# Tail of the second layer norm: last-tile statistics, paired output tiles, and the order of the statistics matmuls

A Trainium2 kernel in raw Bass for eight cores, reviewed for correctness before it was run.

## The reference

~~~python
import numpy as np
import jax
import jax.numpy as jnp
def _softmax(x, axis=-1):
    return jax.nn.softmax(x, axis=axis)
def _gelu(x):
    return jax.nn.gelu(x, approximate=True)
def _silu(x):
    return jax.nn.silu(x)
def _sigmoid(x):
    return jax.nn.sigmoid(x)
def _layernorm(x, axis=-1, eps=1e-5):
    m = jnp.mean(x, axis=axis, keepdims=True)
    v = jnp.var(x, axis=axis, keepdims=True)
    return (x - m) / jnp.sqrt(v + eps)
def _scatter_add(tgt, idx, src, axis=0):
    return tgt.at[idx].add(src)
def _segment_sum(src, seg, n):
    return jax.ops.segment_sum(src, seg, n)
kernel_name = 'mk_seq_postln_d1_jaxref_1024_9ee564'
def setup_inputs(seed: int = 0):
    np.random.seed(seed)
    _w = jnp.asarray
    def _L0_attn_setup():
        import jax, jax.numpy as jnp
        import numpy as np
        D_MODEL, N_HEADS = (1024, 16)
        D_H = D_MODEL // N_HEADS
        D_HR = D_H // 2
        D_LATENT = 256
        THETA = 10000.0
        def rope(x, theta=THETA):
            S, d = (x.shape[-2], x.shape[-1])
            inv = theta ** (-jnp.arange(0, d, 2, dtype=jnp.float32) / d)
            ang = jnp.arange(S, dtype=jnp.float32)[:, None] * inv
            cos, sin = (jnp.cos(ang), jnp.sin(ang))
            x1, x2 = (x[..., 0::2], x[..., 1::2])
            r1 = x1 * cos - x2 * sin
            r2 = x1 * sin + x2 * cos
            return jnp.stack([r1, r2], axis=-1).reshape(x.shape)
        key = jax.random.key(seed)
        ks = jax.random.split(key, 9)
        s = lambda fan_in: 1.0 / np.sqrt(fan_in)
        return {'x': jax.random.normal(ks[0], (4, 2048, D_MODEL), jnp.float32), 'W_DQ': jax.random.normal(ks[1], (D_MODEL, D_LATENT), jnp.float32) * s(D_MODEL), 'W_UQ': jax.random.normal(ks[2], (D_LATENT, N_HEADS * D_H), jnp.float32) * s(D_LATENT), 'W_QR': jax.random.normal(ks[3], (D_LATENT, N_HEADS * D_HR), jnp.float32) * s(D_LATENT), 'W_DKV': jax.random.normal(ks[4], (D_MODEL, D_LATENT), jnp.float32) * s(D_MODEL), 'W_UK': jax.random.normal(ks[5], (D_LATENT, N_HEADS * D_H), jnp.float32) * s(D_LATENT), 'W_UV': jax.random.normal(ks[6], (D_LATENT, N_HEADS * D_H), jnp.float32) * s(D_LATENT), 'W_KR': jax.random.normal(ks[7], (D_MODEL, D_HR), jnp.float32) * s(D_MODEL), 'W_O': jax.random.normal(ks[8], (N_HEADS * D_H, D_MODEL), jnp.float32) * s(N_HEADS * D_H)}
    _L0_attn_in = _L0_attn_setup()
    def _L0_ffn_setup():
        import jax, jax.numpy as jnp
        import numpy as np
        BITS = 8
        LORA_RANK = 16
        LORA_ALPHA = 32
        SCALING = LORA_ALPHA / LORA_RANK
        def fake_quant_weight(w, bits=BITS):
            qmax = 2.0 ** (bits - 1) - 1
            scale = jnp.max(jnp.abs(w)) / qmax
            wq = jnp.clip(jnp.round(w / scale), -qmax - 1, qmax) * scale
            return w + jax.lax.stop_gradient(wq - w)
        def qat_lora_linear(x, W, b, A, B):
            Wq = fake_quant_weight(W)
            base = jnp.einsum('bsi,oi->bso', x, Wq) + b
            lora = jnp.einsum('bsr,or->bso', jnp.einsum('bsi,ri->bsr', x, A), B)
            return base + SCALING * lora
        key = jax.random.key(seed)
        ks = jax.random.split(key, 9)
        d, f = (1024, 4096)
        s_in = 1.0 / np.sqrt(d)
        s_ff = 1.0 / np.sqrt(f)
        return {'hidden_states': jax.random.normal(ks[0], (4, 2048, d), jnp.float32), 'W_fc': jax.random.normal(ks[1], (f, d), jnp.float32) * s_in, 'b_fc': jnp.zeros((f,), jnp.float32), 'A_fc': jax.random.normal(ks[2], (LORA_RANK, d), jnp.float32) * s_in, 'B_fc': jnp.zeros((f, LORA_RANK), jnp.float32), 'W_proj': jax.random.normal(ks[3], (d, f), jnp.float32) * s_ff, 'b_proj': jnp.zeros((d,), jnp.float32), 'A_proj': jax.random.normal(ks[4], (LORA_RANK, f), jnp.float32) * s_ff, 'B_proj': jnp.zeros((d, LORA_RANK), jnp.float32)}
    _L0_ffn_in = _L0_ffn_setup()
    _d = {
        "L0_attn_x": _L0_attn_in["x"],
        "L0_attn_W_DQ": _L0_attn_in["W_DQ"],
        "L0_attn_W_UQ": _L0_attn_in["W_UQ"],
        "L0_attn_W_QR": _L0_attn_in["W_QR"],
        "L0_attn_W_DKV": _L0_attn_in["W_DKV"],
        "L0_attn_W_UK": _L0_attn_in["W_UK"],
        "L0_attn_W_UV": _L0_attn_in["W_UV"],
        "L0_attn_W_KR": _L0_attn_in["W_KR"],
        "L0_attn_W_O": _L0_attn_in["W_O"],
        "L0_ffn_W_fc": _L0_ffn_in["W_fc"],
        "L0_ffn_b_fc": _L0_ffn_in["b_fc"],
        "L0_ffn_A_fc": _L0_ffn_in["A_fc"],
        "L0_ffn_B_fc": _L0_ffn_in["B_fc"],
        "L0_ffn_W_proj": _L0_ffn_in["W_proj"],
        "L0_ffn_b_proj": _L0_ffn_in["b_proj"],
        "L0_ffn_A_proj": _L0_ffn_in["A_proj"],
        "L0_ffn_B_proj": _L0_ffn_in["B_proj"],
    }
    _x0 = _d["L0_attn_x"]
    _d["L0_attn_x"] = jax.random.normal(jax.random.fold_in(jax.random.key(seed), 1), (8, 2048, 1024), dtype=_x0.dtype)
    del _x0
    return _d
def reference(L0_attn_x, L0_attn_W_DQ, L0_attn_W_UQ, L0_attn_W_QR, L0_attn_W_DKV, L0_attn_W_UK, L0_attn_W_UV, L0_attn_W_KR, L0_attn_W_O, L0_ffn_W_fc, L0_ffn_b_fc, L0_ffn_A_fc, L0_ffn_B_fc, L0_ffn_W_proj, L0_ffn_b_proj, L0_ffn_A_proj, L0_ffn_B_proj):
    def _L0_attn_ref(x, W_DQ, W_UQ, W_QR, W_DKV, W_UK, W_UV, W_KR, W_O):
        import jax, jax.numpy as jnp
        import numpy as np
        D_MODEL, N_HEADS = (1024, 16)
        D_H = D_MODEL // N_HEADS
        D_HR = D_H // 2
        D_LATENT = 256
        THETA = 10000.0
        def rope(x, theta=THETA):
            S, d = (x.shape[-2], x.shape[-1])
            inv = theta ** (-jnp.arange(0, d, 2, dtype=jnp.float32) / d)
            ang = jnp.arange(S, dtype=jnp.float32)[:, None] * inv
            cos, sin = (jnp.cos(ang), jnp.sin(ang))
            x1, x2 = (x[..., 0::2], x[..., 1::2])
            r1 = x1 * cos - x2 * sin
            r2 = x1 * sin + x2 * cos
            return jnp.stack([r1, r2], axis=-1).reshape(x.shape)
        B, S, _ = x.shape
        d_qk = D_H + D_HR
        c_q = x @ W_DQ
        Qc = (c_q @ W_UQ).reshape(B, S, N_HEADS, D_H).transpose(0, 2, 1, 3)
        Qr = (c_q @ W_QR).reshape(B, S, N_HEADS, D_HR).transpose(0, 2, 1, 3)
        Qr = rope(Qr)
        c_kv = x @ W_DKV
        Kc = (c_kv @ W_UK).reshape(B, S, N_HEADS, D_H).transpose(0, 2, 1, 3)
        Kr = rope((x @ W_KR)[:, None, :, :])
        Kr = jnp.broadcast_to(Kr, (B, N_HEADS, S, D_HR))
        V = (c_kv @ W_UV).reshape(B, S, N_HEADS, D_H).transpose(0, 2, 1, 3)
        Q = jnp.concatenate([Qc, Qr], axis=-1)
        K = jnp.concatenate([Kc, Kr], axis=-1)
        scores = jnp.einsum('bhqd,bhkd->bhqk', Q, K)
        scores = jnp.clip(scores, -80.0, 80.0)
        causal = jnp.tril(jnp.ones((S, S), dtype=bool))
        scores = jnp.where(causal, scores, -jnp.inf)
        weights = jax.nn.softmax(scores / jnp.sqrt(jnp.float32(d_qk)), axis=-1)
        attn = jnp.einsum('bhqk,bhkd->bhqd', weights, V)
        attn = attn.transpose(0, 2, 1, 3).reshape(B, S, N_HEADS * D_H)
        return attn @ W_O
    def _L0_ffn_ref(hidden_states, W_fc, b_fc, A_fc, B_fc, W_proj, b_proj, A_proj, B_proj):
        import jax, jax.numpy as jnp
        import numpy as np
        BITS = 8
        LORA_RANK = 16
        LORA_ALPHA = 32
        SCALING = LORA_ALPHA / LORA_RANK
        def fake_quant_weight(w, bits=BITS):
            qmax = 2.0 ** (bits - 1) - 1
            scale = jnp.max(jnp.abs(w)) / qmax
            wq = jnp.clip(jnp.round(w / scale), -qmax - 1, qmax) * scale
            return w + jax.lax.stop_gradient(wq - w)
        def qat_lora_linear(x, W, b, A, B):
            Wq = fake_quant_weight(W)
            base = jnp.einsum('bsi,oi->bso', x, Wq) + b
            lora = jnp.einsum('bsr,or->bso', jnp.einsum('bsi,ri->bsr', x, A), B)
            return base + SCALING * lora
        h = qat_lora_linear(hidden_states, W_fc, b_fc, A_fc, B_fc)
        h = jax.nn.gelu(h, approximate=False)
        h = qat_lora_linear(h, W_proj, b_proj, A_proj, B_proj)
        return h
    x = L0_attn_x
    x = _layernorm(x + _L0_attn_ref(x, L0_attn_W_DQ, L0_attn_W_UQ, L0_attn_W_QR, L0_attn_W_DKV, L0_attn_W_UK, L0_attn_W_UV, L0_attn_W_KR, L0_attn_W_O), axis=-1)
    x = _layernorm(x + _L0_ffn_ref(x, L0_ffn_W_fc, L0_ffn_b_fc, L0_ffn_A_fc, L0_ffn_B_fc, L0_ffn_W_proj, L0_ffn_b_proj, L0_ffn_A_proj, L0_ffn_B_proj), axis=-1)
    return x
~~~

## The kernel before

This version passed the check below.

Parts that the change does not touch are left out, as marked.

~~~python
import itertools
import math
import numpy as np
import concourse.bass as bass
import concourse.mybir as mybir
from concourse.bass_utils import run_bass_kernel_spmd
F32 = mybir.dt.float32
F16 = mybir.dt.float16
BF16 = mybir.dt.bfloat16
I8 = mybir.dt.int8
AF = mybir.ActivationFunctionType
ALU = mybir.AluOpType
AXX = mybir.AxisListType.X
S = 2048
D = 1024
H = 16
DH = 64
DHR = 32
DL = 256
DQK = DH + DHR
FF = 4096
RL = 16
MAGIC = 12582912.0
ISQ = 1.0 / math.sqrt(float(DQK))
TC = 256
NTC = S // TC
HI = math.exp(80.0 * ISQ)
LO = math.exp(-80.0 * ISQ)
NPAIR = 8
# ... lines 30 to 36 left out
TILES = pair_units()
NU = len(TILES)
NG = NU * NPAIR
QB_END = [sum(1 for qb, _ in TILES if qb <= b) for b in range(4)]
LAG = 5
NPT = 8
NK = 64
# ... lines 44 to 56 left out
CLIPS = list(itertools.accumulate(
    (diagonal(g % NU) > 0) + (width(g % NU) > diagonal(g % NU)) for g in range(NG)))
SCALE_AT = (140, NG - 26)
def block_end(n):
    return NU * (n // 4) + QB_END[n % 4] - 1
LN_AT = {block_end(n) + LAG: n for n in range(4 * NPAIR)}
EXP_AT = {g + 1: n for g, n in LN_AT.items()}
NORM_AT = {g + 2: n for g, n in LN_AT.items()}
NEXT_AT = (5, 12, 18, 29)
# ... lines 66 to 76 left out
ITEMS = score_items()
def build():
    nc = bass.Bass("TRN2", target_bir_lowering=False)
    def din(name, shape):
        return nc.dram_tensor(name, list(shape), F32, kind="ExternalInput")
# ... lines 82 to 101 left out
    out = nc.dram_tensor("out", [D, S], F32, kind="ExternalOutput")
    base = (nc.sbuf_base + 63) // 64 * 64
    def at(name, shape, dtype, off):
        size = shape[1] * mybir.dt.size(dtype)
        assert off % 32 == 0 and base + off + size <= nc.sbuf_top, name
        return nc.alloc_sbuf_tensor_at(name, list(shape), dtype, offset=base + off)
    XA = at("XA", [128, 8 * S], BF16, 0)
    def xa(i, tok, n):
        c = 4096 * (tok // 512) + 512 * i + tok % 512
        return XA[:, c:c + n]
    WQR = at("WQR", [128, 4 * H * DHR], BF16, 139776)
    WUV = at("WUV", [128, 2 * D], BF16, 143872)
    WDQ = at("WDQ", [128, 8 * DL], BF16, 147968)
    WDKV = at("WDKV", [128, 8 * DL], BF16, 152064)
    WKR = at("WKR", [128, 16 * DHR], BF16, 156160)
    RC = at("RC", [128, S], BF16, 157184)
    RDm = at("RDm", [128, S], BF16, 161280)
    RT = [at("RT%d" % i, [128, 512], BF16, 165376 + 1024 * i) for i in range(2)]
    CQ = at("CQ", [128, 2 * S], BF16, 32768)
    CKV = at("CKV", [128, 2 * S], BF16, 40960)
    QRt = at("QRt", [128, 4 * S], BF16, 49152)
    WUQ = at("WUQ", [128, 2 * D], BF16, 65536)
    WUK = at("WUK", [128, 2 * D], BF16, 69632)
    KRt = at("KRt", [32, S], BF16, 193024)
    QK = [at("QK%d" % b, [128, 4 * S], BF16, 73728 + 16384 * b) for b in range(2)]
    QH = [[QK[b][:, 2048 * i:2048 * i + 2048] for i in range(2)] for b in range(2)]
    KH = [[QK[b][:, 4096 + 2048 * i:6144 + 2048 * i] for i in range(2)] for b in range(2)]
    VP = at("VP", [128, 16 * D], BF16, 106496)
    PTB = [at("PT%d" % i, [128, 1024], BF16, 139264 + 2048 * i) for i in range(NPT)]
    RD = [at("RD%d" % i, [128, 512], F32, 155648 + 2048 * i) for i in range(2)]
    STG = at("STG", [128, 4096], F32, 176640)
    WOB = at("WOB", [128, 8 * D], BF16, 193024)
    TRI = at("TRI", [128, 512], BF16, 209408)
    ONES = at("ONES", [128, 64], BF16, 176128)
    QX = [at("QX%d" % i, [128, 1024], F32, 163840 + 4096 * i) for i in range(3)]
    XR = [at("XR%d" % i, [128, 4096], F32, 32768 + 16384 * i) for i in range(3)]
    AFT = at("AFT", [128, 1024], BF16, 81920)
    APT = at("APT", [128, 1024], BF16, 83968)
    BSF = at("BSF", [128, 1024], BF16, 86016)
    BSP = at("BSP", [128, 1024], BF16, 88064)
    RTF = at("RTF", [128, 32 * D], BF16, 90112)
    RTP = [at("RTP%d" % i, [128, 4096], BF16, o) for i, o in
           enumerate([163840, 49152, 57344, 65536, 73728, 32768, 40960, 155648])]
    YB = [at("YB%d" % i, [128, 512], BF16, 155648 + 1024 * i) for i in range(2)]
    YQ = [at("YQ%d" % i, [128, 512], BF16, 157696 + 1024 * i) for i in range(2)]
    RSC = [at("RSC%d" % i, [128, 512], F32, 159744 + 2048 * i) for i in range(2)]
    YW = [at("YW%d" % i, [128, 1024], F32, 155648 + 4096 * i) for i in range(2)]
    UPt = at("UPt", [128, TC], BF16, 172032)
    PTMP = [at("PTMP%d" % i, [128, TC], F32, 172544 + 1024 * i) for i in range(2)]
    TSQ = [at("TSQ%d" % i, [128, TC], BF16, 174592 + 512 * i) for i in range(2)]
    UO = at("UO", [128, 512], BF16, 175616)
    HH = at("HH", [128, 32 * TC], BF16, 193024)
    OST = [at("OST%d" % i, [128, TC], F32, 176640 + 1024 * i) for i in range(4)]
    TSF = [at("TSF%d" % i, [128, TC], F32, o) for i, o in enumerate([184832, 189952])]
    SUM = [at("SUM%d" % i, [128, TC], F32, 182784 + 1024 * i) for i in range(2)]
    HI2 = [at("HI2_%d" % i, [128, TC], BF16, 190976 + 512 * i) for i in range(2)]
    LO2 = [at("LO2_%d" % i, [128, TC], BF16, 192000 + 512 * i) for i in range(2)]
    OSX = [at("OSX%d" % i, [128, TC], F32, 193024 + 1024 * i) for i in range(8)]
    MB2 = at("MB2", [128, TC], F32, 180736)
    RS2 = at("RS2", [128, TC], F32, 181760)
    MXW = at("MXW", [128, 64], F32, 210432)
    MXT = at("MXT", [1, 256], F32, 159744)
    MX1 = at("MX1", [1, 64], F32, 211328)
    MXR = at("MXR", [128, 2], F32, 211584)
    SML = at("SML", [128, 16], F32, 211616)
    ONERF = at("ONERF", [1, 128], F32, 211680)
    ONEM = at("ONEM", [128, 128], BF16, 212192)
    BFCS = at("BFCS", [128, 32], F32, 212448)
    BPRS = at("BPRS", [128, 8], F32, 212576)
    MAGC = at("MAGC", [128, 1], F32, 212608)
    BIG = nc.alloc_psum_tensor("BIG", [128, 1024], F32)
    PSD = [nc.alloc_psum_tensor("PSD%d" % i, [128, 1024], F32) for i in range(2)]
    PSB = [PSD[0][:, 0:512], PSD[0][:, 512:1024], PSD[1][:, 0:512], PSD[1][:, 512:1024]] + \
        [nc.alloc_psum_tensor("PS%d" % i, [128, 512], F32) for i in (4, 5)]
    BK = [PSB[0], PSB[1], PSB[2], PSB[3], PSB[4], PSB[5], BIG[:, 0:512], BIG[:, 512:1024]]
    OB = [PSB[4], BIG[:, 0:512]]
    DB = [PSB[5], BIG[:, 512:1024]]
    UPB = [BK[0], BK[2], BK[4], BK[3], BK[1]]
    def upb(t, oc):
        if t == 0:
            return UPB[oc % 5][:, 0:TC]
        o = TC * (oc // 4 % 2)
        return BK[4 * (oc // 8 % 2) + oc % 4][:, o:o + TC]
    def dnb(t, dc):
        return BK[(1, 2, 3)[dc % 3] if t else (4, 5, 1)[dc % 3]][:, 0:TC]
    sem = nc.alloc_semaphore
    d_w = {n: sem("d_w%s" % n) for n in ("dkv", "dq", "kr", "uv", "rc", "rd", "qr", "uq", "uk", "tri")}
# ... lines 189 to 234 left out
    s_xt = sem("s_xt")
    d_bias = sem("d_bias")
    d_ad = sem("d_ad")
    s_um = sem("s_um")
    s_uo = sem("s_uo")
    s_fc = sem("s_fc")
    s_gelu = sem("s_gelu")
    s_upm = sem("s_upm")
    s_upt = sem("s_upt")
    s_pr = sem("s_pr")
    s_pa = sem("s_pa")
    s_y2 = sem("s_y2")
    s_sq2 = sem("s_sq2")
    s_stm = sem("s_stm")
    s_l2 = sem("s_l2")
    s_acc = sem("s_acc")
    s_hi = sem("s_hi")
    s_lo = sem("s_lo")
    s_ln = sem("s_ln")
    s_rs = sem("s_rs")
    s_o1 = sem("s_o1")
    s_o2 = sem("s_o2")
    d_out = [sem("d_out%d" % i) for i in range(4)]
    groups = []
    for stage, nb in (("A", 0), ("A", 1), ("B", 0), ("A", 2), ("B", 1), ("A", 3), ("B", 2), ("B", 3)):
        if stage == "A":
            groups += [("kv", nb, 0), ("kv", nb, 1), ("q", nb, 0), ("q", nb, 1), ("kr", nb, 0)]
            continue
        for g in range(4):
            groups += [("qr", nb, g), ("qs", nb, g), ("v", nb, 2 * g), ("v", nb, 2 * g + 1)]
            if g == 0 and nb >= 2:
                groups += [("pq", nb, 0), ("pk", nb, 0)]
        if nb == 1:
            groups += [("pq", 0, 0), ("pk", 0, 0), ("pq", 1, 0), ("pk", 1, 0)]
    ON_ACT = ("kv", "q", "v")
    ON_DVE = ("kr", "qr", "qs")
    acts = list(itertools.accumulate(1 if g[0] in ON_ACT else 0 for g in groups))
    dves = list(itertools.accumulate(1 if g[0] in ON_DVE else 0 for g in groups))
    def evicted(e, j):
        kind, nb, _ = groups[j]
        if kind in ON_ACT:
            e.wait_ge(s_eva, acts[j])
        elif kind in ON_DVE:
            e.wait_ge(s_evd, dves[j])
        elif kind == "pq":
            e.wait_ge(s_qcp, nb + 1)
        else:
# ... lines 282 to 286 left out
    EARLY, EARLY_AT = 14, 160
    BLOCKS = list(range(8, 22)) + list(range(8)) + list(range(22, 32))
# ... lines 289 to 295 left out
    BUF = [4 + k % 3 for k in range(EARLY)] + [k % 7 for k in range(EARLY, 32)] + \
        [0, 1, 2, 3, 0, 1, 9, 10, 2, 3, 11, 12, 13, 14, 15, 16, 17, 18, 19, 20] + \
        [k % 4 for k in range(52, NK)]
    USE = [BUF[:k + 1].count(BUF[k]) for k in range(NK)]
    RESIDUAL = {9: 16, 11: 24, 15: 32}
    ON_SCALAR = range(21, 36)
    ROUND_AT = [3, 4, 5, 6, 7, 8, 9, 10, 12, 13, 16, 17, 18, 20, 21]
# ... lines 303 to 320 left out
    def qk_of(b, i, nb):
        return QK[b][64 * i:64 * i + 64, :].rearrange("p (k h t) -> p k h t", k=2, h=2)[
            :, :, i, 512 * nb:512 * nb + 512]
    def by_blocks(t):
        return t in (0, NTC - 1)
    STM = [0] + list(itertools.accumulate(8 if by_blocks(t) else 1 for t in range(NTC)))
    def released(e, j):
        kind, a, nb = ITEMS[j]
        if kind == "unit":
            e.wait_ge(s_exp, a + 1)
        elif kind == "next":
            e.wait_ge(s_qcp, 4 * a + nb + 1)
            e.wait_ge(s_kcp, 4 * a + nb + 1)
        else:
            e.wait_ge(s_sml, a + 1)
    def heads2(t, a, b):
        return t[:, 0:1024].rearrange("p (h x) -> p h x", h=2)[:, :, a:b]
    def y2(t, dc):
        return xa(dc, TC * t, TC)
    def sp(e):
# ... lines 341 to 363 left out
            e.dma_start(slot_of(k), piece(k)[0]).then_inc(d_qw[BUF[k]], 16)
        for c in range(1, NPAIR - 1):
            e.wait_ge(s_qk, NU * c)
            rotary(c + 1)
            if c == 3:
                maximum(0)
            if c in (4, 5):
                for k in ((0, 1, 2, 3, 4), (5, 6, 7, 8, 9))[c - 4]:
                    fetch(k)
        for k in range(10, EARLY):
            fetch(k)
        maximum(1)
        e.wait_ge(s_ax, 64)
        for k in range(EARLY, NK):
            fetch(k)
        for n in range(8 * NTC):
            t, dc = n // 8, n % 8
            e.wait_ge(s_o2, n + 1)
            src = OSX[dc] if t == NTC - 1 else OST[n % 4]
            e.dma_start(out[128 * dc:128 * dc + 128, TC * t:TC * t + TC],
                        src[:, 0:TC]).then_inc(d_out[n % 4], 16)
        for i in range(4):
            e.wait_ge(d_out[i], 16 * 2 * NTC)
    def pool(e):
        def load(dst, src, done):
            e.dma_start(dst, src).then_inc(done, 16)
        load(WDKV[:, :], wDKV[:, :], d_w["dkv"])
        for i in range(4):
            load(XA[:, 1024 * i:1024 * i + 1024], xP[:, 1024 * i:1024 * i + 1024], d_x0[i])
        load(WDQ[:, :], wDQ[:, :], d_w["dq"])
        load(WKR[:, :], wKR[:, :], d_w["kr"])
        load(RC[0:32, :], ropeC[:, :], d_w["rc"])
        load(RDm[0:32, :], ropeD[:, :], d_w["rd"])
        load(XA[:, 4096:8192], xP[:, 4096:8192], d_x1[0])
        load(WQR[:, :], wQR[:, :], d_w["qr"])
        load(WUV[:, :], wUV[:, :], d_w["uv"])
        load(XA[:, 8192:12288], xP[:, 8192:12288], d_x1[1])
        load(WUQ[:, :], wUQ[:, :], d_w["uq"])
        load(WUK[:, :], wUK[:, :], d_w["uk"])
        load(XA[:, 12288:16384], xP[:, 12288:16384], d_x1[2])
        load(TRI[:, :], trim[:, :], d_w["tri"])
        for ci in range(64):
# ... lines 406 to 409 left out
            e.dma_start(STG[:, 1024 * (ci % 4):1024 * (ci % 4) + 1024],
                        mat[128 * j:128 * j + 128, :]).then_inc(d_ax[ci % 4], 16)
            if ci >= 40 and ci % 2 == 0 and ci < 56:
                ds = (ci - 40) // 2
                if ds == 0:
# ... lines 415 to 421 left out
        for i in range(12):
            nb, o = i // 4, 1024 * (i % 4)
            e.wait_ge(s_qk, NU * (NPAIR - 1) + NU * i // 13)
            e.dma_start(XR[nb][:, o:o + 1024],
                        xP[:, 4096 * nb + o:4096 * nb + o + 1024]).then_inc(d_x2[nb], 16)
        for dst, src in ((AFT, aFCp), (APT, aPRp), (BSF, bFCp), (BSP, bPRp)):
            e.wait_ge(s_qk, NG - 6)
            e.dma_start(dst[:, :], src[:, :]).then_inc(d_ad, 16)
        for i in range(4):
            o = 1024 * i
            e.wait_ge(s_xt, 2 * i + 2)
            e.dma_start(XR[0][:, o:o + 1024], xP[:, 12288 + o:13312 + o]).then_inc(d_x3[i], 16)
    def pe(e):
        for k, (kind, nb, m) in enumerate(groups):
            bank = BK[(k + 4) % 8]
            tok = slice(512 * nb, 512 * nb + 512)
            if k >= 8:
                evicted(e, k - 8)
            if kind in ("kv", "q", "kr"):
# ... lines 441 to 446 left out
                for i in range(8):
                    if nb == 0 and i % 2 == 0:
                        e.wait_ge(d_x0[i // 2], 16)
                    mm = e.matmul(bank[0:cols, 0:512],
# ... lines 451 to 453 left out
            else:
                if kind == "v":
# ... lines 456 to 458 left out
                    pairs = [(CKV[:, 2048 * l + 128 * tc:2048 * l + 128 * tc + 128],
                              WUV[:, D * l + 512 * hf:D * l + 512 * hf + 512]) for l in range(2)]
                elif kind == "pk":
                    e.wait_ge(d_w["uk"], 16)
                    pairs = [(WUK[:, D * l:D * l + 128], CKV[:, 2048 * l:2048 * l + 2048][:, tok])
                             for l in range(2)]
                elif kind == "pq":
                    e.wait_ge(d_w["uq"], 16)
                    pairs = [(WUQ[:, D * l:D * l + 128], CQ[:, 2048 * l:2048 * l + 2048][:, tok])
# ... lines 468 to 572 left out
        for s in range(32):
# ... lines 574 to 580 left out
            for hc in range(8):
                mm = e.matmul(BK[s % 4][:, 0:512],
                              WOB[:, 1024 * ds + 128 * hc:1024 * ds + 128 * hc + 128],
                              xa(hc, 512 * nb, 512), start=(hc == 0), stop=(hc == 7))
# ... lines 585 to 589 left out
        sums(31)
        def statistics(t, dc):
            n = 8 * t + dc
            if dc == 0:
                if t:
                    e.wait_ge(s_l2, 3 * t)
                else:
                    e.wait_ge(s_sub, 32)
            e.wait_ge(s_y2, n + 1)
            e.matmul(BK[6][:, 0:TC], ONEM[:, :], y2(t, dc),
                     start=(dc == 0), stop=(dc == 7))
            e.wait_ge(s_sq2, n + 1)
            e.matmul(BK[7][:, 0:TC], ONEM[:, :], TSQ[n % 2][:, 0:TC],
                     start=(dc == 0), stop=(dc == 7)).then_inc(s_stm, 1)
        def totals(t):
            e.wait_ge(s_l2, 3 * t)
            for i in range(2):
                e.wait_ge(s_hi, 2 * t - 1 + i)
                e.matmul(BK[6 + i][:, 0:TC], ONEM[:, :], HI2[i][:, :], start=True, stop=False)
                e.wait_ge(s_lo, 2 * t - 1 + i)
                mm = e.matmul(BK[6 + i][:, 0:TC], ONEM[:, :], LO2[i][:, :], start=False, stop=True)
            mm.then_inc(s_stm, 1)
        def up(t, oc):
            k = 32 * t + oc
            if t == 0:
                e.wait_ge(s_q2, BLOCKS.index(oc) + 1)
            if t and oc == 0:
                e.wait_ge(s_upt, t)
            elif oc == 0:
                e.wait_ge(s_xt, 8)
                e.wait_ge(s_y, 32)
            if t and oc in (1, 2):
                e.wait_ge(s_pa, 8 * t - 2 + oc)
            elif t and oc == 10:
                e.wait_ge(s_l2, 3 * t)
            elif t and oc in (16, 24):
                e.wait_ge(s_gelu, k - 8)
            elif t == 0 and oc == 2:
                e.wait_ge(s_sub, 24)
            if t == 0 and oc >= 5:
                e.wait_ge(s_gelu, k - 4)
            for i in range(8):
                e.matmul(upb(t, oc), RTF[:, 1024 * oc + 128 * i:1024 * oc + 128 * i + 128],
                         xa(i, TC * t, TC), start=(i == 0 and not (t and oc % 8 >= 4)),
                         stop=False)
            n, o = 8 if t else 4, TC * (t % 2)
            if (oc + 1) % n == 0:
                if oc + 1 == n:
                    e.wait_ge(s_uo, t // 2 + 1)
                for j in range(oc + 1 - n, oc + 1):
                    q, rows = j // 4, slice(32 * (j % 4), 32 * (j % 4) + 32)
                    e.matmul(upb(t, j), BSF[rows, 128 * q:128 * q + 128], UO[rows, o:o + TC],
                             start=False, stop=(j + 4 > oc)).then_inc(s_fc, 1)
        def down(t, dc):
            n = 8 * t + dc
            if t == 0:
                e.wait_ge(s_q2, 32 + 4 * dc + 4)
            if dc >= 3:
                e.wait_ge(s_pa, n - 2)
            elif t == 1:
                e.wait_ge(s_pa, 8)
            for f in range(32):
                if dc == 0 and f >= (24 if t else 28):
                    e.wait_ge(s_gelu, 32 * t + f + 1)
                e.matmul(dnb(t, dc), RTP[dc][:, 128 * f:128 * f + 128],
                         HH[:, TC * f:TC * f + TC], start=(f == 0), stop=False)
        def adapter(t, dc):
            e.wait_ge(s_upt, t + 1)
            e.matmul(dnb(t, dc), BSP[:, 128 * dc:128 * dc + 128], UPt[:, 0:TC],
                     start=False, stop=True).then_inc(s_pr, 1)
        for t in range(NTC):
            for oc in range(32):
                up(t, oc)
                if t == 1 and oc == 1:
                    statistics(0, 7)
                if t > 1 and oc == 6:
                    totals(t - 1)
            e.wait_ge(s_gelu, 32 * t + (24 if t else 28))
            down(t, 0)
            e.wait_ge(s_gelu, 32 * t + 32)
            for f in range(32):
                j = f % 4
                mm = e.matmul(BK[0][32 * j:32 * j + 32, 0:TC], APT[:, 32 * f:32 * f + 32],
                              HH[:, TC * f:TC * f + TC], start=(f < 4), stop=(f >= 28))
            mm.then_inc(s_upm, 1)
            down(t, 1)
            adapter(t, 0)
            adapter(t, 1)
            for dc in range(2, 8):
                down(t, dc)
                if dc == 2 and t in (1, 3, 5):
                    adapt((t + 1) // 2)
                if by_blocks(t):
                    if dc == 2:
                        statistics(t, 0)
                    statistics(t, dc - 1)
                adapter(t, dc)
        statistics(NTC - 1, 7)
    def act(e):
        def logarithm(n):
            e.wait_ge(s_pv, block_end(n) + 1)
            if n >= 2:
                e.wait_ge(s_nrm, n - 1)
            e.activation(RD[n % 2][:, :], DB[n % 2][:, 0:512], AF.Ln).then_inc(s_dln, 1)
        def reciprocal(n):
            e.wait_ge(s_dln, n + 1)
            e.activation(RD[n % 2][:, :], RD[n % 2][:, :], AF.Exp, scale=-1.0).then_inc(s_rd, 1)
        def mean_square(nb):
            e.wait_ge(s_st1, 8 * nb + 8)
            if nb >= 2:
                e.wait_ge(s_xt, 8 * nb - 8)
            e.activation(RSC[nb % 2][:, :], BK[4 + 2 * (nb % 2)][:, 0:512],
                         AF.Square).then_inc(s_l1c, 1)
        def deviation(nb):
            rsc = RSC[nb % 2]
# ... lines 705 to 708 left out
        for k, (kind, nb, m) in enumerate(groups):
            bank = BK[(k + 4) % 8]
            if kind in ON_ACT or kind == "pq":
                e.wait_ge(s_mm0, k + 1)
            if kind in ("kv", "q"):
                dst = CKV if kind == "kv" else CQ
                e.copy(dst[:, 2048 * m + 512 * nb:2048 * m + 512 * nb + 512],
                       bank[:, 0:512]).then_inc(s_eva, 1)
            elif kind == "v":
                e.copy(VP[:, :].rearrange("p (c k x) -> p c k x", c=8, k=16)[
                    :, 4 * (m % 2):4 * (m % 2) + 4, 4 * nb + m // 2, :],
                    bank[:, 0:512].rearrange("p (c x) -> p c x", c=4)).then_inc(s_eva, 1)
            elif kind == "pq":
                e.copy(QH[0][0][0:64, 512 * nb:512 * nb + 512], bank[0:64, 0:512])
                e.copy(QH[0][1][64:128, 512 * nb:512 * nb + 512],
                       bank[64:128, 0:512]).then_inc(s_qcp, 1)
        for j, (kind, a, nb) in enumerate(ITEMS):
            if kind == "unit":
# ... lines 727 to 734 left out
                if a in EXP_AT:
                    reciprocal(EXP_AT[a])
            elif kind == "next":
                e.wait_ge(s_prd, 4 * a + nb - 3)
                e.copy(qk_of(a % 2, 0, nb), PSD[j % 2][0:64, 0:1024].rearrange(
# ... lines 740 to 748 left out
        for s in range(32):
# ... lines 750 to 756 left out
            e.copy(YB[s % 2][:, :], y).then_inc(s_yc, 1)
            e.activation(YQ[s % 2][:, :], y, AF.Square).then_inc(s_sq1, 1)
            if s in (9, 17, 25):
                mean_square((s - 9) // 8)
# ... lines 761 to 767 left out
        def deviations(t):
            e.wait_ge(s_l2, 3 * t + 3)
            e.activation(RS2[:, :], RS2[:, :], AF.Ln).then_inc(s_ln, 1)
            e.wait_ge(s_ln, t + 1)
            e.activation(RS2[:, :], RS2[:, :], AF.Exp, scale=-0.5).then_inc(s_rs, 1)
        e.wait_ge(d_bias, 32)
        for t in range(NTC):
            for oc in range(32):
                k = 32 * t + oc
                e.wait_ge(s_fc, k - k % 8 + 8 if t else k + 1)
                if t:
                    e.wait_ge(s_pr, 8 * t)
                e.activation(HH[:, TC * oc:TC * oc + TC], upb(t, oc), AF.Gelu,
                             bias=BFCS[:, oc:oc + 1], scale=SML[:, 2:3]).then_inc(s_gelu, 1)
            if t:
                deviations(t - 1)
            for dc in range(8):
                n = 8 * t + dc
                e.wait_ge(s_pr, n + 1)
                if n >= 2:
                    e.wait_ge(s_y2, n - 1)
                e.activation(PTMP[n % 2][:, 0:TC], dnb(t, dc),
                             AF.Identity, bias=BPRS[:, dc:dc + 1],
                             scale=SML[:, 5:6]).then_inc(s_pa, 1)
                e.wait_ge(s_y2, n + 1)
                if by_blocks(t):
                    if dc >= 2:
                        e.wait_ge(s_stm, STM[t] + dc - 1)
                    e.activation(TSQ[n % 2][:, 0:TC], y2(t, dc),
                                 AF.Square).then_inc(s_sq2, 1)
                else:
                    if n >= 10:
                        e.wait_ge(s_acc, 2 * (n - 9))
                    e.activation(TSF[n % 2][:, 0:TC], y2(t, dc),
                                 AF.Square).then_inc(s_sq2, 1)
        deviations(NTC - 1)
    def dve(e):
        def round_piece(k):
            landed(e, k)
            e.tensor_scalar(slot_of(k), slot_of(k), SML[:, 0:1] if k < 32 else SML[:, 3:4], MAGIC,
                            ALU.mult, ALU.add).then_inc(s_q1v, 1)
        def integers(k):
            if k in ON_SCALAR:
                e.wait_ge(s_q1, k - ON_SCALAR[0] + 1)
            else:
                e.wait_ge(s_q1v, k + 1 if k < ON_SCALAR[0] else k + 1 - len(ON_SCALAR))
            e.tensor_scalar(piece(k)[1], slot_of(k), MAGIC, None,
                            ALU.subtract).then_inc(s_q2, 1)
        def quant_step(k):
            if k < NK:
                round_piece(k)
            integers(k - 1)
        e.memset(ONES[:, :], 1.0).then_inc(s_ones, 1)
        for b in range(2):
# ... lines 822 to 834 left out
        for k, (kind, nb, m) in enumerate(groups):
            bank = BK[(k + 4) % 8]
            tok = slice(512 * nb, 512 * nb + 512)
            if kind in ON_DVE or kind == "pk":
                e.wait_ge(s_mm0, k + 1)
            if kind == "kr":
# ... lines 841 to 848 left out
                e.tensor_add(KRt[0:32, tok], RT[0][0:32, :], RT[1][0:32, :]).then_inc(s_kro, 1)
            elif kind == "qr":
                e.wait_ge(s_kro, keys)
                if queries:
                    e.wait_ge(s_qro, queries)
                queries += 1
                e.tensor_mul(RT[0][:, :], bank[:, 0:512], RC[:, tok]).then_inc(s_evd, 1)
            elif kind == "qs":
                e.tensor_mul(RT[1][:, :], bank[:, 0:512], RDm[:, tok]).then_inc(s_evd, 1)
                e.wait_ge(s_evd, dves[k])
                e.tensor_add(QRt[:, 2048 * m:2048 * m + 2048][:, tok], RT[0][:, :],
                             RT[1][:, :]).then_inc(s_qro, 1)
            elif kind == "pk":
                e.tensor_copy(KH[0][0][0:64, tok], bank[0:64, 0:512])
                e.tensor_copy(KH[0][1][64:128, tok], bank[64:128, 0:512]).then_inc(s_kcp, 1)
# ... lines 864 to 871 left out
        def scale(m):
# ... lines 873 to 883 left out
            e.tensor_scalar(MX1[0:1, c + 2:c + 3], MX1[0:1, c + 2:c + 3], -1.0, 2.0, ALU.mult,
                            ALU.add).then_inc(s_mx1, 1)
            e.wait_ge(s_mx1, n + 4)
            e.tensor_mul(MX1[0:1, c + 1:c + 2], MX1[0:1, c + 1:c + 2],
                         MX1[0:1, c + 2:c + 3]).then_inc(s_mx1, 1)
            e.wait_ge(s_mx1, n + 5)
            for j, (src, f) in enumerate(((c + 1, 127.0), (c + 1, 254.0), (c, 1.0 / 127.0))):
                e.tensor_scalar(MX1[0:1, 32 + 3 * m + j:33 + 3 * m + j], MX1[0:1, src:src + 1], f,
                                None, ALU.mult).then_inc(s_mx1, 1)
        def moments(nb):
            bank, rsc = 5 + 2 * (nb % 2), RSC[nb % 2]
            e.wait_ge(s_l1c, nb + 1)
            e.scalar_tensor_tensor(rsc[:, :], BK[bank][:, 0:512], 1e-5, rsc[:, :], ALU.add,
                                   ALU.subtract).then_inc(s_l1, 1)
        def centred(nb, md):
            y = XR[nb % 3][:, 512 * md:512 * md + 512]
            if md == 0:
                e.wait_ge(s_l1, nb + 1)
            e.tensor_sub(y, y, BK[4 + 2 * (nb % 2)][:, 0:512]).then_inc(s_sub, 1)
        def normal(nb, md):
            y = XR[nb % 3][:, 512 * md:512 * md + 512]
# ... lines 905 to 908 left out
        def factor(nb):
            e.wait_ge(s_um, nb + 1)
            e.tensor_scalar(UO[:, :], BK[5 if nb == 0 else 4][:, 0:512], SML[:, 1:2], None,
                            ALU.mult).then_inc(s_uo, 1)
        e.wait_ge(d_w["tri"], 16)
        for j, (kind, g, _) in enumerate(ITEMS):
            if j + 1 < len(ITEMS):
                then, c, nb = ITEMS[j + 1]
                if then == "next":
                    e.wait_ge(s_prd, 4 * c + nb - 3)
                    e.tensor_copy(qk_of(c % 2, 1, nb), PSD[(j + 1) % 2][64:128, 0:1024].rearrange(
                        "p (k t) -> p k t", k=2)).then_inc(s_kcp, 1)
                elif then == "scale":
                    e.wait_ge(s_smm, c + 1)
                    e.tensor_copy(SML[:, 3 * c:3 * c + 3],
# ... lines 924 to 936 left out
            if ext > lo:
                e.tensor_scalar(heads2(pt, lo, ext), heads2(pt, lo, ext), HI, LO, ALU.min,
                                ALU.max).then_inc(s_clip, 1)
            if g % 4 == 1 and g < 256:
                absmax(g // 4)
            if g + 8 in SCALE_AT:
# ... lines 943 to 948 left out
            k = (g - EARLY_AT) // 8
            if 0 <= k < EARLY and (g - EARLY_AT) % 8 == 0:
                if k == 0:
                    e.wait_ge(s_sml, 1)
                round_piece(k)
            if 0 <= k < EARLY and (g - EARLY_AT) % 8 == 3:
                e.wait_ge(s_pv, NU * (k // 2 + 1))
                integers(k)
            if g >= NG - 14 and g % 2 == 0:
                round_piece(EARLY + (g - NG + 14) // 2)
        normalise(4 * NPAIR - 1)
        for s in range(32):
            nb, ds = s // 8, s % 8
            y = XR[nb % 3][:, 512 * ds:512 * ds + 512]
            if nb < 3 and ds == 0:
                e.wait_ge(d_x2[nb], 16 * 4)
            elif nb == 3 and ds % 2 == 0:
                e.wait_ge(d_x3[ds // 2], 16)
            e.wait_ge(s_wom, s + 1)
            e.tensor_add(y, BK[s % 4][:, 0:512], y).then_inc(s_y, 1)
            if s in (11, 19, 27):
                moments((s - 11) // 8)
            subs, muls = normal_of(s)
            for mb, md in subs:
                centred(mb, md)
            if s == 0:
                e.wait_ge(s_pv, NG)
            if s < 3:
                for k in ((0, 1, 2), (3, 4), (5, 6))[s]:
                    integers(EARLY + k)
            elif s - 1 in ROUND_AT:
                integers(ON_SCALAR[ROUND_AT.index(s - 1)])
            for mb, md in muls:
                normal(mb, md)
        for md in (6, 7):
            centred(2, md)
        normal(2, 4)
        factor(0)
        for md in (5, 6, 7):
            normal(2, md)
        moments(3)
        round_piece(36)
        quant_step(37)
        for md in range(0, 8, 2):
            centred(3, md)
            centred(3, md + 1)
            normal(3, md)
            normal(3, md + 1)
        def centre(t, dc):
            n = 8 * t + dc
            if t < NTC - 1:
                if n >= 4:
                    e.wait_ge(d_out[n % 4], 16 * (n // 4))
                o = OST[n % 4]
            else:
                o = OSX[dc]
            e.tensor_sub(o[:, 0:TC], y2(t, dc), MB2[:, :]).then_inc(s_o1, 1)
        def divide(t, dc):
            n = 8 * t + dc
            if dc == 0:
                e.wait_ge(s_rs, t + 1)
            e.wait_ge(s_o1, n + 1)
            o = OST[n % 4] if t < NTC - 1 else OSX[dc]
            e.tensor_mul(o[:, 0:TC], o[:, 0:TC], RS2[:, :]).then_inc(s_o2, 1)
        def gather(t, dc):
            n = 8 * t + dc
            for i, src in ((0, y2(t, dc)), (1, TSF[n % 2][:, 0:TC])):
                e.wait_ge(s_sq2 if i else s_y2, n + 1)
                if dc:
                    e.wait_ge(s_acc, 2 * (n - 8) - 1 + i)
                    e.tensor_add(SUM[i][:, :], SUM[i][:, :], src).then_inc(s_acc, 1)
                else:
                    e.tensor_copy(SUM[i][:, :], src).then_inc(s_acc, 1)
        def split(t):
            for i in range(2):
                e.wait_ge(s_acc, 16 * t - 1 + i)
                e.tensor_copy(HI2[i][:, :], SUM[i][:, :]).then_inc(s_hi, 1)
            for i in range(2):
                e.wait_ge(s_hi, 2 * t - 1 + i)
                e.tensor_sub(LO2[i][:, :], SUM[i][:, :], HI2[i][:, :]).then_inc(s_lo, 1)
        kq = 38
        for t in range(NTC):
# ... lines 1031 to 1035 left out
            if t:
                e.wait_ge(s_pr, 8 * t)
            e.tensor_scalar(UPt[:, 0:TC], BK[0][:, 0:TC], SML[:, 4:5], None,
                            ALU.mult).then_inc(s_upt, 1)
            for dc in range(8):
# ... lines 1041 to 1045 left out
                e.wait_ge(s_pa, n + 1)
                if t and dc == 0:
                    e.wait_ge(s_stm, STM[t])
                e.tensor_add(y2(t, dc), PTMP[n % 2][:, 0:TC], y2(t, dc)).then_inc(s_y2, 1)
                if t:
                    centre(t - 1, dc)
                    if dc:
                        divide(t - 1, dc - 1)
                if dc and not by_blocks(t):
                    gather(t, dc - 1)
                if dc == 3 and t in (1, 3, 5):
                    factor((t + 1) // 2)
            if not by_blocks(t):
                gather(t, 7)
                split(t)
            if t:
                divide(t - 1, 7)
                e.wait_ge(s_o2, 8 * t)
            e.wait_ge(s_stm, STM[t + 1])
            e.tensor_copy(MB2[:, :], BK[6][:, 0:TC]).then_inc(s_l2, 1)
            e.wait_ge(s_l2, 3 * t + 1)
            e.tensor_mul(RS2[:, :], MB2[:, :], MB2[:, :]).then_inc(s_l2, 1)
            e.wait_ge(s_l2, 3 * t + 2)
            e.scalar_tensor_tensor(RS2[:, :], BK[7][:, 0:TC], 1e-5, RS2[:, :], ALU.add,
                                   ALU.subtract).then_inc(s_l2, 1)
        for dc in range(8):
            centre(NTC - 1, dc)
        for dc in range(8):
            divide(NTC - 1, dc)
    with nc.Block("main") as blk:
        blk.sync(sp)
        blk.vector(dve)
        blk.scalar(act)
        blk.tensor(pe)
        blk.gpsimd(pool)
    return nc
_HOST_CACHE = {}
def _host_constants():
    if "c" in _HOST_CACHE:
        return _HOST_CACHE["c"]
    inv = 10000.0 ** (-np.arange(0, DHR, 2, dtype=np.float64) / DHR)
    ang = np.arange(S, dtype=np.float64)[:, None] * inv[None, :]
    cos = np.cos(ang).astype(np.float32)
    sin = np.sin(ang).astype(np.float32)
    C32 = np.zeros((32, S), np.float32)
    D32 = np.zeros((32, S), np.float32)
    C32[0::2, :] = cos.T
# ... lines 1093 to 1096 left out
    tri = np.tile(tri, (1, 4))
# ... lines 1098 to 1152 left out
~~~

## The change

The change shortens the end of the kernel. For the last token tile, the scalar engine squares the mean straight out of PSUM into `RS2`, and the vector engine then forms the variance, and centres and scales in four double-width operations each on a paired `OSX`, reading the mean from `BK[6]` instead of copying it to `MB2`. Tile 0's statistics matmuls are delayed by one block so that the tensor engine waits less for the squares. `moments(3)` moves earlier so that the last first-norm deviation can start sooner.

~~~diff
--- before.py
+++ after.py
@@ -155,9 +155,9 @@
     TSF = [at("TSF%d" % i, [128, TC], F32, o) for i, o in enumerate([184832, 189952])]
     SUM = [at("SUM%d" % i, [128, TC], F32, 182784 + 1024 * i) for i in range(2)]
     HI2 = [at("HI2_%d" % i, [128, TC], BF16, 190976 + 512 * i) for i in range(2)]
     LO2 = [at("LO2_%d" % i, [128, TC], BF16, 192000 + 512 * i) for i in range(2)]
-    OSX = [at("OSX%d" % i, [128, TC], F32, 193024 + 1024 * i) for i in range(8)]
+    OSX = [at("OSX%d" % i, [128, 2 * TC], F32, 193024 + 2048 * i) for i in range(4)]
     MB2 = at("MB2", [128, TC], F32, 180736)
     RS2 = at("RS2", [128, TC], F32, 181760)
     MXW = at("MXW", [128, 64], F32, 210432)
     MXT = at("MXT", [1, 256], F32, 159744)
@@ -249,8 +249,9 @@
     s_l2 = sem("s_l2")
     s_acc = sem("s_acc")
     s_hi = sem("s_hi")
     s_lo = sem("s_lo")
+    s_msq = sem("s_msq")
     s_ln = sem("s_ln")
     s_rs = sem("s_rs")
     s_o1 = sem("s_o1")
     s_o2 = sem("s_o2")
@@ -378,9 +379,9 @@
             fetch(k)
         for n in range(8 * NTC):
             t, dc = n // 8, n % 8
             e.wait_ge(s_o2, n + 1)
-            src = OSX[dc] if t == NTC - 1 else OST[n % 4]
+            src = OSX[dc // 2][:, TC * (dc % 2):TC * (dc % 2) + TC] if t == NTC - 1 else OST[n % 4]
             e.dma_start(out[128 * dc:128 * dc + 128, TC * t:TC * t + TC],
                         src[:, 0:TC]).then_inc(d_out[n % 4], 16)
         for i in range(4):
             e.wait_ge(d_out[i], 16 * 2 * NTC)
@@ -659,10 +660,10 @@
                      start=False, stop=True).then_inc(s_pr, 1)
         for t in range(NTC):
             for oc in range(32):
                 up(t, oc)
-                if t == 1 and oc == 1:
-                    statistics(0, 7)
+                if t == 1 and oc < 2:
+                    statistics(0, 6 + oc)
                 if t > 1 and oc == 6:
                     totals(t - 1)
             e.wait_ge(s_gelu, 32 * t + (24 if t else 28))
             down(t, 0)
@@ -678,9 +679,11 @@
             for dc in range(2, 8):
                 down(t, dc)
                 if dc == 2 and t in (1, 3, 5):
                     adapt((t + 1) // 2)
-                if by_blocks(t):
+                if t == 0:
+                    statistics(t, dc - 2)
+                elif by_blocks(t):
                     if dc == 2:
                         statistics(t, 0)
                     statistics(t, dc - 1)
                 adapter(t, dc)
@@ -799,8 +802,10 @@
                     if n >= 10:
                         e.wait_ge(s_acc, 2 * (n - 9))
                     e.activation(TSF[n % 2][:, 0:TC], y2(t, dc),
                                  AF.Square).then_inc(s_sq2, 1)
+        e.wait_ge(s_stm, STM[NTC])
+        e.activation(RS2[:, :], BK[6][:, 0:TC], AF.Square).then_inc(s_msq, 1)
         deviations(NTC - 1)
     def dve(e):
         def round_piece(k):
             landed(e, k)
@@ -981,13 +986,13 @@
             for mb, md in muls:
                 normal(mb, md)
         for md in (6, 7):
             centred(2, md)
+        moments(3)
         normal(2, 4)
         factor(0)
         for md in (5, 6, 7):
             normal(2, md)
-        moments(3)
         round_piece(36)
         quant_step(37)
         for md in range(0, 8, 2):
             centred(3, md)
@@ -995,22 +1000,18 @@
             normal(3, md)
             normal(3, md + 1)
         def centre(t, dc):
             n = 8 * t + dc
-            if t < NTC - 1:
-                if n >= 4:
-                    e.wait_ge(d_out[n % 4], 16 * (n // 4))
-                o = OST[n % 4]
-            else:
-                o = OSX[dc]
-            e.tensor_sub(o[:, 0:TC], y2(t, dc), MB2[:, :]).then_inc(s_o1, 1)
+            if n >= 4:
+                e.wait_ge(d_out[n % 4], 16 * (n // 4))
+            e.tensor_sub(OST[n % 4][:, :], y2(t, dc), MB2[:, :]).then_inc(s_o1, 1)
         def divide(t, dc):
             n = 8 * t + dc
             if dc == 0:
                 e.wait_ge(s_rs, t + 1)
             e.wait_ge(s_o1, n + 1)
-            o = OST[n % 4] if t < NTC - 1 else OSX[dc]
-            e.tensor_mul(o[:, 0:TC], o[:, 0:TC], RS2[:, :]).then_inc(s_o2, 1)
+            o = OST[n % 4]
+            e.tensor_mul(o[:, :], o[:, :], RS2[:, :]).then_inc(s_o2, 1)
         def gather(t, dc):
             n = 8 * t + dc
             for i, src in ((0, y2(t, dc)), (1, TSF[n % 2][:, 0:TC])):
                 e.wait_ge(s_sq2 if i else s_y2, n + 1)
@@ -1060,19 +1061,31 @@
                 split(t)
             if t:
                 divide(t - 1, 7)
                 e.wait_ge(s_o2, 8 * t)
+            if t == NTC - 1:
+                break
             e.wait_ge(s_stm, STM[t + 1])
             e.tensor_copy(MB2[:, :], BK[6][:, 0:TC]).then_inc(s_l2, 1)
             e.wait_ge(s_l2, 3 * t + 1)
             e.tensor_mul(RS2[:, :], MB2[:, :], MB2[:, :]).then_inc(s_l2, 1)
             e.wait_ge(s_l2, 3 * t + 2)
             e.scalar_tensor_tensor(RS2[:, :], BK[7][:, 0:TC], 1e-5, RS2[:, :], ALU.add,
                                    ALU.subtract).then_inc(s_l2, 1)
-        for dc in range(8):
-            centre(NTC - 1, dc)
-        for dc in range(8):
-            divide(NTC - 1, dc)
+        e.wait_ge(s_msq, 1)
+        e.scalar_tensor_tensor(RS2[:, :], BK[7][:, 0:TC], 1e-5, RS2[:, :], ALU.add,
+                               ALU.subtract).then_inc(s_l2, 3)
+        mean = BK[6][:, 0:TC].unsqueeze(1).broadcast_to([128, 2, TC])
+        dev = RS2[:, :].unsqueeze(1).broadcast_to([128, 2, TC])
+        y = XA[:, 12288:16384].rearrange("p (c x) -> p c x", c=8)[:, :, 256:512]
+        for i in range(4):
+            e.tensor_sub(OSX[i][:, :].rearrange("p (c x) -> p c x", c=2), y[:, 2 * i:2 * i + 2, :],
+                         mean).then_inc(s_o1, 2)
+        e.wait_ge(s_rs, NTC)
+        for i in range(4):
+            o = OSX[i][:, :].rearrange("p (c x) -> p c x", c=2)
+            e.wait_ge(s_o1, 8 * NTC - 6 + 2 * i)
+            e.tensor_mul(o, o, dev).then_inc(s_o2, 2)
     with nc.Block("main") as blk:
         blk.sync(sp)
         blk.vector(dve)
         blk.scalar(act)
~~~

## The check

The check is the build for the chip, then a run in the instruction-level simulator with its race detector on. The run must end, and the outputs must be finite and agree with the reference within bounds. The ways it can end:

A. it passes
B. a data race: two accesses to the same memory (SBUF, PSUM or DRAM) that nothing orders, a PSUM bank conflict among them
C. a semaphore race: a wait that different increments can meet, or an increment or clear that is not ordered with a wait and can change what the wait sees
D. deadlock or hang: instructions wait on each other for ever, whether the build finds the cycle, the simulator stops, or the run times out
E. NaN or inf turns up in an output or on the way
F. wrong values: finite, but they differ from the reference by more than the check allows
G. a read of memory that was never written or still holds another tile's data, or an access out of bounds
H. the build refuses the kernel: no space, an operand or instruction that the hardware rules do not allow, or a check of the builder such as low-precision accumulation
I. the chip stops the program with an error

## The review, before the run

**Counts.** `STM` is [0,8,9,…,14,22]. `s_stm` gets 8 increments from tile 0, 6 from `totals(1..6)` and 8 from tile 7, so `e.wait_ge(s_stm, STM[NTC])` is reachable. `s_l2` reaches 21 over t=0..6, and the final `.then_inc(s_l2, 3)` gives the 24 that `deviations(7)` needs. `s_o1` and `s_o2` stand at 56 and then go 58, 60, 62, 64. The waits `8 * NTC - 6 + 2 * i` and SP's `n + 1` match these values. `s_rs` reaches 8.

**Tile 0 statistics.** `statistics(0, dc-2)` now precedes `adapter(0, dc)`. ACT's wait before rewriting `TSQ` is `s_stm >= dc-1`, which is exactly that block. Blocks 6 and 7 follow `up(1,0)` and `up(1,1)`, which use BK[0] and BK[1]. BK[6] and BK[7] are not reused until `up(1,10)`, which waits on `s_l2`. No cycle and no lost accumulation appears.

**`moments(3)` earlier.** It needs `mean_square(3)`, whose `s_xt >= 16` is already met because 20 normals precede it. `centred(2,6)` and `centred(2,7)` still come first. Some PE and ACT lines here are not shown, but nothing visible makes `sums(31)` depend on `normal(2,4)` or `factor(0)`.

**`OSX` over `HH`.** Both start at 193024. The writes follow `s_msq`, which follows `s_stm` 22, and that comes after every `down(7,·)`. This is safe. The four tiles occupy the same 8192 bytes as before.

**Indices.** `XA[:, 12288:16384]`, viewed as 8×512 and cut at 256:512, equals `y2(7, dc)`. SP's slices of `OSX[dc // 2]` match the pairs. Each final vector operation has at most one PSUM input. ACT has finished with BK[6] before DVE reads it.

**`RS2`, the least trusted place.** It has a new writer: ACT's `e.activation(RS2[:, :], BK[6][:, 0:TC], AF.Square)`. The earlier readers are `divide(6, dc)` on DVE, through `e.tensor_mul(o[:, :], o[:, :], RS2[:, :])`. Before the change DVE made the first overwrite itself, after `divide(t - 1, 7)` and `e.wait_ge(s_o2, 8 * t)`. That wait still stands on DVE, but it no longer guards the writer.

ACT's only new gate is `s_stm >= 22`. Its last increment comes from `statistics(7,7)`, which waits for `s_y2 >= 64` and `s_sq2 >= 64`. On DVE at t=7, dc=7 the order is:

1. `tensor_add(y2(7,7))`, which raises `s_y2` to 64.
2. `centre(6,7)`.
3. `divide(6,6)`.
4. After the loop, `divide(6,7)`.

So the token that releases PE, and through it ACT, is issued before the last two reads of `RS2`. Neither PE nor ACT waits on `s_o2` anywhere in that chain. `s_sq2` is ACT's own square of `y2(7,7)` and adds no later DVE event.

The timing is close as well. From `s_y2` = 64, ACT needs one 256-column square (about 0.4 µs) and PE two short matmuls. DVE needs three fp32 operations of roughly 0.3 µs or more, with an `s_o1` wait. The overwrite can land during `divide(6,7)`, so tile 6's last blocks could be multiplied by a squared mean. A happens-before detector reports this write against those reads whatever the exact timing.

The missing edge is `e.wait_ge(s_o2, 8 * (NTC - 1))` on ACT before the Square. A separate buffer for the squared mean would also do.

**Build risk.** Compute increments of 2 and 3, and the `unsqueeze(1).broadcast_to` views, are not used elsewhere in the visible code. They are a smaller doubt.

Chances: A 8%, B 79%, C 2%, D 2%, E 0.5%, F 2%, G 0.5%, H 5.5%, I 0.5%.

Forecast: B

## The result

The version failed with a data race.

~~~text
RaceCondition: Single-core race (core 0)
WRITE(RS2_127) without proper synchronization with prior op READ(RS2_127) which is DVE instruction #1152, but this WRITE is only synchronized with DVE instructions through #1149.
Prior Instruction I-2755 : DVE TensorTensor out=[dt.float32@OST3_113_set:[[256, 128], [1, 256]]] in=[dt.float32@OST3_113_set:[[256, 128], [1, 256]], dt.float32@RS2_127_set:[[256, 128], [1, 256]]] op=AluOpType.mult  update:S[s_o2]++1
Current Instruction I-5279 : ACT Activation out=[dt.float32@RS2_127_set:[[256, 128], [1, 256]]] in=[dt.float32@BIG_set:[[1024, 128], [1, 256]], 0, 1, 0] func=ActivationFunctionType.Square  update:S[s_msq]++1
~~~

## The repair

A later version passed the same check. Against the failing version:

~~~diff
--- before.py
+++ after.py
@@ -797,18 +797,19 @@
                     if dc >= 2:
                         e.wait_ge(s_stm, STM[t] + dc - 1)
                     e.activation(TSQ[n % 2][:, 0:TC], y2(t, dc),
                                  AF.Square).then_inc(s_sq2, 1)
                 else:
                     if n >= 10:
                         e.wait_ge(s_acc, 2 * (n - 9))
                     e.activation(TSF[n % 2][:, 0:TC], y2(t, dc),
                                  AF.Square).then_inc(s_sq2, 1)
+        e.wait_ge(s_o2, 8 * NTC - 8)
         e.wait_ge(s_stm, STM[NTC])
         e.activation(RS2[:, :], BK[6][:, 0:TC], AF.Square).then_inc(s_msq, 1)
         deviations(NTC - 1)
     def dve(e):
         def round_piece(k):
             landed(e, k)
             e.tensor_scalar(slot_of(k), slot_of(k), SML[:, 0:1] if k < 32 else SML[:, 3:4], MAGIC,
                             ALU.mult, ALU.add).then_inc(s_q1v, 1)
         def integers(k):
~~~

## Why

**The fault.** The change hands the first overwrite of `RS2` at the end of the kernel from the vector engine to the scalar engine. The new lines are:

`e.wait_ge(s_stm, STM[NTC])`
`e.activation(RS2[:, :], BK[6][:, 0:TC], AF.Square).then_inc(s_msq, 1)`

Before the change, DVE ran `e.tensor_mul(RS2[:, :], MB2[:, :], MB2[:, :])` itself. That came after `divide(t - 1, 7)` and `e.wait_ge(s_o2, 8 * t)`, so the earlier readers of `RS2` had finished. The wait still stands on DVE, but it does not hold back ACT.

**What ACT knows.** `STM[NTC]` is 22. The 22nd increment of `s_stm` comes from `statistics(7, 7)`, which waits for `s_y2` and `s_sq2` at 64. The 64th `s_y2` comes from DVE's `tensor_add` at t=7, dc=7. The 64th `s_sq2` is ACT's own square of that block, which itself waited for the same `s_y2`. So the latest DVE event behind ACT's Square is that `tensor_add`.

**What DVE still has to do.** After that add, with no lines left out and with `gather` and `split` skipped because `by_blocks(7)` holds, DVE issues:

1. `centre(6, 7)`
2. `divide(6, 6)`, which reads `RS2`
3. `divide(6, 7)`, which reads `RS2`

**The message.** The tool says the write is ordered after DVE only through #1149, while the read is #1152. The distance of three is the list above, if waits do not take numbers: #1149 is the `tensor_add` and #1152 is `divide(6, 7)`. The operands agree. `divide(6, 7)` has n = 55, 55 % 4 = 3, and the message shows `OST3` multiplied by `RS2` with `update:S[s_o2]++1`. The current instruction is the ACT Square into `RS2` that increments `s_msq`. By the code, `divide(6, 6)` is equally unordered, though the message names only the later read.

**The repair.** It is one line on ACT, before the Square: `e.wait_ge(s_o2, 8 * NTC - 8)`. The value is 56. Tiles 0 to 6 give 8 increments each, so the 56th is `divide(6, 7)`. The next increment of `s_o2` comes only from the final paired multiplies, which follow `s_msq`. The value therefore cannot be met by anything later, and it covers every earlier reader of `RS2`.

No cycle arises. `divide(6, 7)` depends on `deviations(6)` and the `s_pa` increments of tile 7, which ACT issued earlier in its program, and on SP draining earlier output tiles. This is a true cure: it adds the missing write-after-read edge.

**What has nothing to do with it.** The repair touches no other line of the change. The paired `OSX`, the broadcast views, the increments of 2 and 3, the delayed tile 0 statistics and the earlier `moments(3)` all stay in the version that passed.

**Not settled.** No run shows whether the overwrite would have landed inside `divide(6, 7)` or given wrong values, since the detector reported the order alone.

## On a chip

It could do harm: the Trainium skill page on the architecture says the engines run in parallel and that unsynchronised access to the same memory is a real hazard, and nothing in the code holds ACT back until DVE's last two reads of `RS2`, so the last blocks of tile 6 could be multiplied by a squared mean instead of the reciprocal deviation. By the timing formulas on the ScalarE, TensorE and VectorE pages the two paths are of similar length, roughly a microsecond, so the outcome would hang on small delays. Not run on a chip.

## The review in hindsight

The review named the fault, the two instructions and the repair. The deciding step was asking about `RS2` as a buffer that had gained a writer on another engine: "That wait still stands on DVE, but it no longer guards the writer."

It then traced the new writer's only gate back through `s_stm` to the `tensor_add` that raises `s_y2` to 64, and listed what DVE issues after it. The tool's gap from #1149 to #1152 matches that list.

Its proposed `e.wait_ge(s_o2, 8 * (NTC - 1))` is the same value, 56, as the line in the repair. The smaller doubt about broadcast views and larger compute increments is answered by the later version, which keeps them and passes. No real flaw is apparent.

## What to carry to other kernels

When a write to a shared buffer moves from one engine to another, list the buffer's earlier readers and check that the new writer waits, directly or through a chain, for the last of them on each engine. A wait left on the old engine orders nothing for the new one unless the new one waits on something the old engine does after it. To test a semaphore reached through a chain, follow it back to the last instruction of the reading engine that it proves complete, then read on in that engine's program for reads issued after it.
